# A change to a kernel

A Trainium2 kernel in raw Bass. Each change is traced through the code before it is run; then its result is given, and at the end why.

## The kernel

This version passes the check below. Parts that the changes do not touch are left out, as marked.

~~~python
from contextlib import ExitStack
import concourse.bass as bass
from concourse import mybir
F32 = mybir.dt.float32
I32 = mybir.dt.int32
BF16 = mybir.dt.bfloat16
ALU = mybir.AluOpType
ACT = mybir.ActivationFunctionType
AX = mybir.AxisListType
RMAX = bass.bass_isa.ReduceOp.max
P = 128
D = 64
GT = 4
BT = 8
BE = BT * P
W = 64
SLOTS = 4
# ... lines 18 to 22 left out
class Shapes:
    def __init__(self, n_nodes, n_edges, r0, r1):
        self.N, self.E, self.R0, self.R1 = n_nodes, n_edges, r0, r1
        self.NG = -(-n_nodes // (GT * P))
        self.NT = self.NG * GT
        self.NPAD = self.NT * P
        self.NWIN = max(self.NPAD, n_nodes + W)
        self.NREAL = -(-n_edges // BE)
        self.OVERLAP = self.NREAL * BE - n_edges
        self.ROUNDS = -(-self.NREAL // SLOTS)
        self.NB = self.ROUNDS * SLOTS
class Item:
    def __init__(self, i, k, slots, done, used):
        self.i, self.k, self.slots, self.done, self.used = i, k, slots, done, used
        self.slot, self.bank = k % slots, k % 2
        self.number = i * slots + k
    def exists(self, among=None):
        n = self.number
        return not isinstance(n, int) or (n >= 0 and (among is None or n < among))
    def first_use(self):
        return isinstance(self.number, int) and self.number < self.slots
    def count(self):
        return self.done + (self.k + 1)
    def slot_count(self, each):
        return (self.used + (self.k // self.slots + 1)) * each
    def back(self, lag):
        return Item(self.i, self.k - lag, self.slots, self.done, self.used)
def each_block(eng, sh, passes, step, drain=0, peeled=1, at_end=None):
    with eng.Fori(0, passes) as j:
        for i in range(peeled):
            done, used = eng.snap(j * sh.NB + i * SLOTS), eng.snap(j * sh.ROUNDS + i)
            for k in range(SLOTS):
                step(Item(i, k, SLOTS, done, used))
        with eng.Fori(peeled, sh.ROUNDS - 1) as i:
            done, used = eng.snap(j * sh.NB + i * SLOTS), eng.snap(j * sh.ROUNDS + i)
            for k in range(SLOTS):
                step(Item(i, k, SLOTS, done, used))
        done = eng.snap(j * sh.NB + (sh.NB - SLOTS))
        used = eng.snap(j * sh.ROUNDS + (sh.ROUNDS - 1))
        for k in range(SLOTS + drain):
# ... lines 63 to 82 stand in the diff
        @block.gpsimd
        def _(pool):
            nc.gpsimd.memset(m.ident[:, :], 0.0).then_inc(s_zero, 1)
            pool.wait_ge(s_zero, 1)
            nc.gpsimd.affine_select(out=m.ident[:, :], in_=m.ident[:, :], compare_op=ALU.not_equal, fill=1.0,
                                    base=0, pattern=[[-1, P]], channel_multiplier=1).then_inc(s_const, 1)
            nc.gpsimd.iota(m.iota[:, :], pattern=[[1, W]], base=0, channel_multiplier=0,
                           allow_small_or_imprecise_dtypes=True).then_inc(s_const, 1)
            nc.gpsimd.iota(m.lane[:, :], pattern=[[0, 1]], base=0, channel_multiplier=1,
                           allow_small_or_imprecise_dtypes=True).then_inc(s_const, 1)
# ... lines 93 to 99 stand in the diff
    loads_of = [4 * ((r > 0) + (n - r)) * 16 for n, r in zip(rows_of, real_of)]
    loaded = [sem(f"idx_loaded{q}") for q in range(2)]
    indexed, masked, turned = sem("idx_made"), sem("idx_masked"), sem("idx_turned")
    taken = [sem("idx_taken_v"), sem("idx_taken_s")]
    stored = [sem(f"idx_stored{q}") for q in range(2)]
    bounds, spans_ready = sem("idx_bounds"), sem("idx_spans")
# ... lines 106 to 258 stand in the diff
    eng.dma_start(dst[0:sh.N - whole * P, whole, :], dram[whole * P:sh.N, :]).then_inc(loaded, 16)
def layernorm_relu(nc, sem, sh, name, h, x, scratch, x_dram=None, h_dram=None):
    cleared, loaded, made, root, kept = (sem(f"{name}_{x}") for x in ("cleared", "loaded", "made", "root", "kept"))
    with ExitStack() as local:
        def sb(what):
            return local.enter_context(nc.sbuf_tensor(f"{name}_{what}", [P, sh.NT], F32))
        mean, var, std, rstd = sb("mean"), sb("var"), sb("std"), sb("rstd")
        wide = [P, sh.NT, D]
        with nc.Block() as block:
            @block.sync
            def _(sp):
                if x_dram is not None:
                    sp.wait_ge(cleared, 1)
                    load_nodes(sp, sh, x, x_dram, loaded)
                if h_dram is not None:
                    sp.wait_ge(made, 7)
                    sp.dma_start(h_dram.rearrange("(t p) d -> p t d", p=P), h[:, :, :]).then_inc(kept, 16)
                    sp.wait_ge(kept, 16)
            @block.vector
            def _(dve):
                v = nc.vector
                if x_dram is not None:
                    v.memset(x[:, sh.N // P:sh.NT, :], 0.0).then_inc(cleared, 1)
                    dve.wait_ge(loaded, 32)
                v.tensor_reduce(mean[:, :], x[:, :, :], AX.X, ALU.add).then_inc(made, 1)
                dve.wait_ge(made, 1)
                v.scalar_tensor_tensor(h[:, :, :], mean[:, :].unsqueeze(2).to_broadcast(wide), -1.0 / D, x[:, :, :],
                                       ALU.mult, ALU.add).then_inc(made, 1)
                dve.wait_ge(made, 2)
                v.tensor_tensor(scratch[:, :, :], h[:, :, :], h[:, :, :], ALU.mult).then_inc(made, 1)
                dve.wait_ge(made, 3)
                v.tensor_reduce(var[:, :], scratch[:, :, :], AX.X, ALU.add).then_inc(made, 1)
                dve.wait_ge(made, 4)
                v.tensor_scalar(std[:, :], var[:, :], 1.0 / D, LN_EPS, ALU.mult, ALU.add).then_inc(made, 1)
                dve.wait_ge(root, 1)
                v.reciprocal(rstd[:, :], std[:, :]).then_inc(made, 1)
                dve.wait_ge(made, 6)
                v.scalar_tensor_tensor(h[:, :, :], h[:, :, :], 0.0, rstd[:, :].unsqueeze(2).to_broadcast(wide),
                                       ALU.max, ALU.mult).then_inc(made, 1)
                dve.wait_ge(made, 7)
            @block.scalar
# ... lines 300 to 306 stand in the diff
    banks = n_rel // per_bank
    w_in, staged, turned, ht_ready, projected, rooted = (sem(f"{name}_{x}") for x in (
# ... lines 309 to 314 stand in the diff
            return local.enter_context(nc.sbuf_tensor(f"{name}_{what}", shape, F32))
        def psum(what, lanes, n):
            return [local.enter_context(nc.psum_tensor(f"{name}_{what}{q}", [lanes, 512], F32)) for q in range(n)]
        w = sb("w", [D, n_rel, D])
        w_root, b_root = sb("w_root", [D, D]), sb("b_root", [D, 1])
        h_tile = sb("h_tile", [P, 2, GT, D])
        ht = sb("ht", [D, 2, GT * P])
        rows = sb("rows", [P, 2, GT, n_rel, wide])
        ps_t = psum("ps_t", D, 2)
        ps_w = [psum(f"ps_w{u}", P, banks) for u in range(2)]
        ps_r = psum("ps_r", D, 2) if root is not None else None
        def columns(g):
            return bass.ds(g.number * (GT * P), GT * P)
        with nc.Block() as block:
            @block.sync
            def _(sp):
                sp.dma_start(w[:, :, :], weights.rearrange("r i o -> i r o")).then_inc(w_in, 16)
                if root is not None:
# ... lines 333 to 352 stand in the diff
                def turn(g):
                    if g.back(2).exists():
                        pe.wait_ge(ht_ready, g.back(2).count())
                    pe.wait_ge(staged, g.count())
                    hold(pe, m)
                    for u in range(GT):
                        last = nc.tensor.transpose(ps_t[g.slot][:, u * P:(u + 1) * P], h_tile[:, g.slot, u, :],
                                                   m.ident[:, :])
                    last.then_inc(turned, 1)
                def project(g):
                    pe.wait_ge(ht_ready, g.count())
                    if root is not None:
                        if g.back(2).exists():
# ... lines 366 to 369 left out
                    for u in range(GT):
                        if u >= 2 or g.back(1).exists():
                            pe.wait_ge(rows_ready, (g.done + g.k) * GT + (u - 1))
                        for b in range(banks):
                            last = nc.tensor.matmul(
                                ps_w[u % 2][b][:, 0:per_bank * D], ht[:, g.slot, u * P:(u + 1) * P],
                                w[:, b * per_bank:(b + 1) * per_bank, :].rearrange("i r o -> i (r o)"),
                                start=True, stop=True)
                        last.then_inc(projected, 1)
                def step(g):
                    if h is not None and g.exists(sh.NG):
# ... lines 381 to 387 stand in the diff
                    act.wait_ge(w_in, n_w)
                def copy_turned(g):
                    if g.back(2).exists():
                        act.wait_ge(projected, g.back(2).count() * GT)
                    if h is not None:
                        act.wait_ge(turned, g.count())
                        nc.scalar.copy(ht[:, g.slot, :], ps_t[g.slot][:, :]).then_inc(ht_ready, 1)
# ... lines 395 to 398 left out
                def copy_h(g):
                    if g.back(2).exists():
                        act.wait_ge(stored[g.slot], g.back(2).slot_count(16))
                    hold(act, m)
                    nc.scalar.copy(rows[:, g.slot, :, :, 0:D],
                                   h[:, bass.ds(g.number * GT, GT), :].unsqueeze(2).to_broadcast(
                                       [P, GT, n_rel, D])).then_inc(copies_ready, 1)
                def start_sums(g):
                    act.wait_ge(rooted, g.count())
                    hold(act, m)
                    nc.scalar.activation(m.sums[0:D, columns(g)], ps_r[g.slot][:, :], ACT.Identity,
                                         bias=b_root[:, :]).then_inc(sums_ready, 1)
                def step(g):
                    if g.exists(sh.NG):
                        copy_turned(g)
                        if with_h:
# ... lines 415 to 424 stand in the diff
                        dve.wait_ge(projected, (g.done + g.k) * GT + (u + 1))
                        for b in range(banks):
                            last = nc.vector.tensor_copy(
# ... lines 428 to 434 stand in the diff
    if t.back(2).exists():
        pool.wait_ge(used, t.back(2).count())
        hold(pool, m)
    nc.gpsimd.tensor_copy(slots[:, t.slot, :, :], source).then_inc(staged, 1)
def passes_of(eng, m):
    span = eng.value_load(m.span_i[0:1, 0:1], min_val=0, max_val=m.max_span)
    return eng.snap(span // W + 1)
def near_or_far(eng, m, program):
    place = eng.value_load(m.span_i[0:1, 1:2], min_val=0, max_val=m.max_place)
    with eng.If(place < P):
        program(True)
    with eng.Else():
        program(False)
def next_windows(nc, dve, sh, m, moved, j):
    nc.vector.tensor_scalar(m.base_f[:, :], m.base_f[:, :], float(W), float(sh.N), ALU.add, ALU.min
                            ).then_inc(moved, 1)
    nc.vector.tensor_scalar(m.base_i[:, :], m.base_i[:, :], W, sh.N, ALU.add, ALU.min).then_inc(moved, 1)
    dve.wait_ge(moved, (j + 1) * 2)
def first_windows(nc, sem, m, name):
    spread = sem(f"{name}_windows")
    with nc.Block() as block:
        @block.sync
        def _(sp):
            sp.dma_start(m.base_f[:, :], m.base_f_dram.rearrange("b a -> (b a)").partition_broadcast(P)
                         ).then_inc(spread, 16)
            sp.dma_start(m.base_i[:, :], m.base_i_dram.rearrange("b a -> a b")).then_inc(spread, 16)
            sp.wait_ge(spread, 32)
def attention_edges(nc, sem, sh, m, table, edge_attr):
    loaded = [sem(f"att_loaded{q}") for q in range(SLOTS)]
# ... lines 464 to 473 left out
    with ExitStack() as local:
        def sb(name, shape, dt=F32):
            return local.enter_context(nc.sbuf_tensor(name, shape, dt))
        def psum(name):
            return [local.enter_context(nc.psum_tensor(f"{name}{q}", [P, 512], F32)) for q in range(2)]
# ... lines 479 to 481 left out
        near = sb("att_near", [P, SLOTS, BT, D])
# ... lines 483 to 493 left out
        ps_turn, ps_spread = (local.enter_context(nc.psum_tensor(n, [P, 512], F32)) for n in ("ps_turn", "ps_spread"))
        ps_place = local.enter_context(nc.psum_tensor("ps_place", [P, BE], F32))
# ... lines 496 to 627 left out
                    def step(b):
                        for stage, lag in stages:
                            if b.back(lag).exists(sh.NB):
                                stage(b.back(lag))
# ... lines 632 to 696 left out
                    def step(b):
                        for stage, lag in stages:
                            if b.back(lag).exists(sh.NB):
                                stage(b.back(lag))
# ... lines 701 to 708 left out
        def sb(name, shape):
            return local.enter_context(nc.sbuf_tensor(name, shape, F32))
# ... lines 711 to 721 left out
            def _(sp):
                sp.wait_ge(w_zero, 1)
                sp.dma_start(w_raw[0:D, 0:D], fc1).then_inc(w_in, 16)
                sp.dma_start(w_raw[D:P, D:P], fc2).then_inc(w_in, 16)
            @block.gpsimd
            def _(pool):
                each_group(pool, sh, lambda g: stage_group(
                    nc, pool, sh, m, g, sums_tile,
                    m.sums[:, bass.ds(g.number * (GT * P), GT * P)].rearrange("f (t p) -> f t p", p=P), staged, turned))
# ... lines 731 to 759 left out
                def step(g):
                    for stage, lag in ((turn_sums, 0), (turn_pairs, 1), (mix, 2)):
                        if g.back(lag).exists(sh.NG):
                            stage(g.back(lag))
# ... lines 764 to 779 left out
                def step(g):
                    for stage, lag in ((copy_pairs, 1), (leaks, 2)):
                        if g.back(lag).exists(sh.NG):
                            stage(g.back(lag))
# ... lines 784 to 814 left out
                def step(g):
                    for stage, lag in ((neighbours, 0), (residual, 2)):
                        if g.back(lag).exists(sh.NG):
                            stage(g.back(lag))
                each_group(dve, sh, step, drain=2, peeled=2)
                dve.wait_ge(kept, sh.NG)
def relation_edges(nc, sem, sh, m, name, table):
    loaded = [sem(f"{name}_loaded{q}") for q in range(SLOTS)]
# ... lines 823 to 826 left out
    with ExitStack() as local:
        def sb(what, shape, dt=F32):
            return local.enter_context(nc.sbuf_tensor(f"{name}_{what}", shape, dt))
# ... lines 830 to 832 left out
        ps_sum = [local.enter_context(nc.psum_tensor(f"{name}_ps{q}", [D, 512], F32)) for q in range(2)]
# ... lines 834 to 836 left out
            def _(sp):
                def step(b):
                    if not b.first_use():
                        sp.wait_ge(summed, b.back(SLOTS).count())
                    sp.dma_start(rows[:, b.slot, :, :].rearrange("p a t -> p (a t)"),
                                 m.rows_dram[bass.ds(b.number, 1), :, :].rearrange("b p c -> p (b c)")
                                 ).then_inc(loaded[b.slot], 16)
                each_block(sp, sh, passes_of(sp, m), step, at_end=lambda j: sp.wait_ge(summed, (j + 1) * sh.NB))
# ... lines 845 to 873 left out
                def step(b):
                    if b.exists(sh.NB):
                        one_hot(b)
                    if b.back(1).exists():
                        add_sums(b.back(1))
# ... lines 879 to 882 left out
            def _(pe):
                def step(b):
                    pe.wait_ge(alike_ready, b.count())
                    pe.wait_ge(src_in[b.slot], b.slot_count(16 * BT))
                    if b.back(2).exists():
                        pe.wait_ge(added, b.back(2).count())
                    for t in range(BT):
                        last = nc.tensor.matmul(ps_sum[b.bank][:, 0:W], msg[:, b.slot, t, :], alike[:, b.slot, t, :],
                                                start=(t == 0), stop=(t == BT - 1))
                    last.then_inc(summed, 1)
                each_block(pe, sh, passes_of(pe, m), step)
def output(nc, sem, sh, m, x, out):
    staged, turned, ready, stored = (sem("out_" + x) for x in ("staged", "turned", "ready", "stored"))
    whole = sh.N // (GT * P)
    with ExitStack() as local:
        sums_tile = local.enter_context(nc.sbuf_tensor("sums_tile_out", [D, 2, GT, P], F32))
        ps = [local.enter_context(nc.psum_tensor(f"out_ps{q}", [P, 512], F32)) for q in range(2)]
        with nc.Block() as block:
            @block.gpsimd
            def _(pool):
                each_group(pool, sh, lambda g: stage_group(
                    nc, pool, sh, m, g, sums_tile,
                    m.sums[0:D, bass.ds(g.number * (GT * P), GT * P)].rearrange("f (t p) -> f t p", p=P), staged, turned))
            @block.tensor
            def _(pe):
                def step(g):
                    if g.back(2).exists():
                        pe.wait_ge(ready, g.back(2).count())
                    pe.wait_ge(staged, g.count())
                    hold(pe, m)
                    for u in range(GT):
                        last = nc.tensor.transpose(ps[g.slot][:, u * D:(u + 1) * D], sums_tile[:, g.slot, u, :],
                                                   m.ident[0:D, 0:D])
                    last.then_inc(turned, 1)
                each_group(pe, sh, step)
            @block.vector
            def _(dve):
                def step(g):
                    dve.wait_ge(turned, g.count())
                    xx = x[:, bass.ds(g.number * GT, GT), :]
                    nc.vector.tensor_tensor(xx, xx, ps[g.slot][:, 0:GT * D].rearrange("p (t d) -> p t d", d=D),
                                            ALU.add).then_inc(ready, 1)
                each_group(dve, sh, step)
            @block.sync
            def _(sp):
                def step(g):
                    sp.wait_ge(ready, g.count())
                    sp.dma_start(out[bass.ds(g.number * (GT * P), GT * P), :].rearrange("(t p) d -> p t d", p=P),
                                 x[:, bass.ds(g.number * GT, GT), :]).then_inc(stored, 16)
                each_group(sp, sh, step, groups=whole)
                sp.wait_ge(ready, sh.NG)
                tiles, dmas = sh.N // P, whole
                if tiles > whole * GT:
                    sp.dma_start(out[whole * GT * P:tiles * P, :].rearrange("(t p) d -> p t d", p=P),
                                 x[:, whole * GT:tiles, :]).then_inc(stored, 16)
                    dmas += 1
                if sh.N > tiles * P:
                    sp.dma_start(out[tiles * P:sh.N, :], x[0:sh.N - tiles * P, tiles, :]).then_inc(stored, 16)
                    dmas += 1
                sp.wait_ge(stored, 16 * dmas)
class Shared:
    pass
def build(nc, x, src, dst, edge_attr, type0, type1, w_rel, fc1, fc2, w1, root1, b1, w2, root2, b2, out):
    sh = Shapes(x.shape[0], src.shape[0], w_rel.shape[0], w1.shape[0])
    m = Shared()
    m.max_span = sh.N - 1
    m.max_place = sh.N * sh.R0
    m.rows_dram = nc.dram_tensor("edge_rows", (sh.NB, P, 4 * BT), I32, kind="Internal").ap()
    m.near_dram = nc.dram_tensor("edge_near", (sh.NB, BE), BF16, kind="Internal").ap()
    m.near_base_dram = nc.dram_tensor("near_base_int", (sh.NB, BT), I32, kind="Internal").ap()
    m.base_i_dram = nc.dram_tensor("base_int", (sh.NB, 1), I32, kind="Internal").ap()
    m.base_f_dram = nc.dram_tensor("base_float", (sh.NB, 1), F32, kind="Internal").ap()
    table0 = nc.dram_tensor("table0", (sh.NPAD, sh.R0, 2 * D), F32, kind="Internal").ap()
    table1 = nc.dram_tensor("table1", (sh.NPAD, sh.R1, D), F32, kind="Internal").ap()
    h_dram = nc.dram_tensor("h0", (sh.NPAD, D), F32, kind="Internal").ap()
    with ExitStack() as ctx:
        def sem(name):
            return ctx.enter_context(nc.semaphore(name))
        def sb(name, shape, dt=F32):
            return ctx.enter_context(nc.sbuf_tensor(name, shape, dt))
        m.held = sem("held")
        m.ident, m.ones, m.iota = sb("ident", [P, P]), sb("ones", [P, P]), sb("iota", [P, W])
        m.lane, m.ones_bf = sb("lane", [P, 1]), sb("ones_bf", [1, P], BF16)
        m.base_i, m.base_f = sb("base_i", [1, sh.NB], I32), sb("base_f", [P, sh.NB])
        m.span_i = sb("span_i", [1, 2], I32)
# ... lines 968 to 978 stand in the diff
        with nc.sbuf_tensor("h_b", wide, F32) as h_b, nc.sbuf_tensor("sq_b", wide, F32) as sq_b:
            reloaded = sem("reloaded")
            x_clear = sem("x_clear")
            with nc.Block() as block:
                @block.vector
                def _(dve):
                    nc.vector.memset(x_b[:, sh.N // P:sh.NT, :], 0.0).then_inc(x_clear, 1)
                @block.sync
                def _(sp):
                    sp.dma_start(h_b[:, :, :], h_dram.rearrange("(t p) d -> p t d", p=P)).then_inc(reloaded, 16)
                    sp.wait_ge(x_clear, 1)
                    load_nodes(sp, sh, x_b, x, reloaded)
                    sp.wait_ge(reloaded, 48)
            attention_output(nc, sem, sh, m, x_b, h_b, fc1, fc2)
            layernorm_relu(nc, sem, sh, "ln1", h_b, x_b, sq_b)
            first_windows(nc, sem, m, "conv1")
            relation_table(nc, sem, sh, m, "tab1", table1, w1, sh.R1, h=h_b, root=root1, bias=b1)
        relation_edges(nc, sem, sh, m, "conv1", table1)
        first_windows(nc, sem, m, "conv2")
        relation_table(nc, sem, sh, m, "tab2", table1, w2, sh.R1, root=root2, bias=b2)
        relation_edges(nc, sem, sh, m, "conv2", table1)
        output(nc, sem, sh, m, x_b, out)
_INS = ["x", "src", "dst", "edge_attr_64", "edge_type_10", "edge_type_8", "L0_gnn_relation_weight",
# ... lines 1002 to 1018 left out
~~~

## The check

Each version is built for the chip and then run in the instruction-level simulator with its race detector on. The run must end, and the outputs must be finite and agree with the reference within bounds. A version can fail by a data race, a semaphore race, a deadlock, NaN or inf, wrong values, a read of memory that it has not written, or a refusal by the build. The simulator fills memory that was never written with NaN and refuses most reads of bytes that still belong to an earlier tile. The race detector takes semaphore waits and drains, with what follows from them, as order. Queue order serves between TensorE's matmuls and transposes, except in the row-tile case below; on another engine it does not order a compute instruction's write after an earlier compute instruction's read, whatever the distance. It also counts as data races, when nothing orders them, two engines on one PSUM bank and 32-partition quadrant, reads included; two matmuls from different row tiles of one tiling mode into one bank and quadrant; and two Pool instructions in which different Q7 cores both read or both write the same 16 partitions, the cores being counted from each operand's start partition. A wait on an engine's compute instruction covers its earlier compute instructions. Most reads of SBUF or PSUM bytes last written under another tensor's name are refused, padding included.

## Change 1, to the kernel above

~~~diff
--- before.py
+++ after.py
@@ -63,20 +63,36 @@
             step(Item(sh.ROUNDS - 1, k, SLOTS, done, used))
         if at_end:
             at_end(j)
-def each_group(eng, sh, step, drain=0, peeled=1, groups=None):
+def each_group(eng, sh, step, drain=0, peeled=1, groups=None, between=None, pieces=0):
     n = sh.NG if groups is None else groups
     rounds = n // 2
     peeled = min(peeled, rounds - 1)
     for i in range(peeled):
         for k in range(2):
             step(Item(i, k, 2, i * 2, i))
-    if rounds - 1 > peeled:
-        with eng.Fori(peeled, rounds - 1) as i:
-            for k in range(2):
-                step(Item(i, k, 2, i * 2, i))
+    done = peeled
+    for piece in range(pieces + 1):
+        until = max(done, 1 + (rounds - 2) * (piece + 1) // (pieces + 1))
+        if until > done:
+            with eng.Fori(done, until) as i:
+                for k in range(2):
+                    step(Item(i, k, 2, i * 2, i))
+        done = until
+        if piece < pieces:
+            between(piece)
     last = rounds - 1
     for k in range(2 + n % 2 + drain):
         step(Item(last, k, 2, last * 2, last))
+class Beside:
+    def __init__(self, pieces):
+        self.pieces = pieces
+        self.before, self.piece, self.after = {}, {}, {}
+    def start(self, name):
+        self.before.get(name, lambda: None)()
+    def end(self, name):
+        self.after.get(name, lambda: None)()
+    def within(self, name):
+        return {"between": self.piece.get(name), "pieces": self.pieces}
 def constants(nc, sem, m):
     s_zero, s_const = sem("ident_zeroed"), sem("constants_ready")
     with nc.Block() as block:
@@ -93,7 +109,7 @@
             nc.gpsimd.memset(m.ones[:, :], 1.0).then_inc(s_const, 1)
             nc.gpsimd.memset(m.ones_bf[:, :], 1.0).then_inc(s_const, 1)
             pool.wait_ge(s_const, 5)
-def edge_indices(nc, sem, sh, m, src, dst, type0, type1):
+def edge_indices(nc, sem, sh, m, local, engines, src, dst, type0, type1):
     NG = -(-sh.NB // P)
     rows_of = [min(P, sh.NB - g * P) for g in range(NG)]
     real_of = [min(n, sh.NREAL - 1 - g * P) for g, n in enumerate(rows_of)]
@@ -106,153 +122,160 @@
     near_ready = sem("idx_near")
     span_lane, span_all_ready, span_int, spread = (sem("idx_" + x) for x in (
         "span_lane", "span_all", "span_int", "spread"))
-    with ExitStack() as local:
-        def sb(name, shape, dt):
-            return local.enter_context(nc.sbuf_tensor(name, shape, dt))
-        raws = [[sb(f"raw_{n}{q}", [P, BE], I32) for n in ("src", "dst", "type0", "type1")] for q in range(2)]
-        vals = [sb(f"val{q}", [P, 4, BE], F32) for q in range(2)]
-        turned_rows = [sb(f"rows_i{q}", [P, P, 4, BT], I32) for q in range(2)]
-        bmins, bmax = [sb(f"bmin{q}", [P, 1], F32) for q in range(2)], sb("bmax", [P, 1], F32)
-        span1, span_all = sb("span1", [P, 2], F32), sb("span_all", [P, 2], F32)
-        bmins_i = [sb(f"bmin_i{q}", [P, 1], I32) for q in range(2)]
-        spans = sb("spans", [P, 2, NG], F32)
-        tbase, tbases_i = sb("tbase", [P, BT], F32), [sb(f"tbase_i{q}", [P, BT], I32) for q in range(2)]
-        near, nears_bf = sb("near", [P, BE], F32), [sb(f"near_bf{q}", [P, BE], BF16) for q in range(2)]
-        ps = [local.enter_context(nc.psum_tensor(f"ps_turn{n}", [P, 4, P], F32)) for n in range(2)]
-        def take(eng, copy, g, t):
-            n = rows_of[g]
-            eng.wait_ge(turned, BT * g + t + 1)
-            rows_i = turned_rows[g % 2]
-            if g >= 2:
-                eng.wait_ge(stored[g % 2], 80 * (g // 2))
-            copy(rows_i[:, 0:n, 0:3, t], ps[t % 2][:, 0:3, 0:n].rearrange("p a b -> p b a")).then_inc(taken[t % 2], 1)
-            copy(rows_i[:, 0:n, 3, t].bitcast(F32), ps[t % 2][:, 3, 0:n]).then_inc(taken[t % 2], 1)
-        def take_all(eng, copy, g, first):
-            for t in range(first, BT, 2):
-                take(eng, copy, g, t)
-        with nc.Block() as block:
-            @block.sync
-            def _(sp):
-                def load(g):
-                    n, real = rows_of[g], real_of[g]
-                    if g >= 2:
-                        sp.wait_ge(indexed, 4 * (g - 1))
-                    for t, a in zip(raws[g % 2], (src, dst, type0, type1)):
-                        if real > 0:
-                            sp.dma_start(t[0:real, :], a[g * P * BE:(g * P + real) * BE].rearrange(
-                                "(b e) -> b e", e=BE)).then_inc(loaded[g % 2], 16)
-                        for row in range(real, n):
-                            sp.dma_start(t[row:row + 1, :], a[sh.E - BE:sh.E].rearrange("(b e) -> b e", e=BE)
-                                         ).then_inc(loaded[g % 2], 16)
-                def store(g):
-                    n, q = rows_of[g], g % 2
-                    sp.wait_ge(near_ready, 5 * (g + 1))
-                    sp.dma_start(m.near_dram[g * P:g * P + n, :], nears_bf[q][0:n, :]).then_inc(stored[q], 16)
-                    sp.dma_start(m.near_base_dram[g * P:g * P + n, :], tbases_i[q][0:n, :]).then_inc(stored[q], 16)
-                    sp.wait_ge(bounds, 2 * (g + 1))
-                    sp.dma_start(m.base_i_dram[g * P:g * P + n, :], bmins_i[q][0:n, :]).then_inc(stored[q], 16)
-                    sp.dma_start(m.base_f_dram[g * P:g * P + n, :], bmins[q][0:n, :]).then_inc(stored[q], 16)
-                    for s in taken:
-                        sp.wait_ge(s, BT * (g + 1))
-                    sp.dma_start(m.rows_dram[g * P:g * P + n, :, :].rearrange("b p c -> p b c"),
-                                 turned_rows[q][:, 0:n, :, :].rearrange("p b a t -> p b (a t)")
-                                 ).then_inc(stored[q], 16)
-                load(0)
-                for g in range(NG):
-                    if g + 1 < NG:
-                        load(g + 1)
-                    store(g)
-                for q in range(2):
-                    sp.wait_ge(stored[q], 80 * ((NG + 1 - q) // 2))
-                sp.dma_start(m.base_f[:, :], m.base_f_dram.rearrange("b a -> (b a)").partition_broadcast(P)
-                             ).then_inc(spread, 16)
-                sp.dma_start(m.base_i[:, :], m.base_i_dram.rearrange("b a -> a b")).then_inc(spread, 16)
-                sp.dma_start(m.near_base[:, :], m.near_base_dram.rearrange("(a b) t -> a (b t)", a=1)
-                             ).then_inc(spread, 16)
-                sp.wait_ge(spread, 48)
-            @block.vector
-            def _(dve):
-                v = nc.vector
-                v.memset(spans[:, :, :], 0.0).then_inc(spans_ready, 1)
-                dve.wait_ge(spans_ready, 1)
-                arrived = [0, 0]
-                for g in range(NG):
-                    n, q = rows_of[g], g % 2
-                    arrived[q] += loads_of[g]
-                    dve.wait_ge(loaded[q], arrived[q])
-                    if g >= 2:
-                        dve.wait_ge(turned, BT * (g - 1))
-                        dve.wait_ge(stored[q], 80 * (g // 2))
-                    r_src, r_dst, r_t0, r_t1 = (t[0:n, :] for t in raws[q])
-                    val, bmin, bmin_i, tbase_i, near_bf = vals[q], bmins[q], bmins_i[q], tbases_i[q], nears_bf[q]
-                    v.scalar_tensor_tensor(val[0:n, 0, :], r_src, float(sh.R0), r_t0, ALU.mult, ALU.add
-                                           ).then_inc(indexed, 1)
-                    v.scalar_tensor_tensor(val[0:n, 1, :], r_dst, float(sh.R0), r_t0, ALU.mult, ALU.add
-                                           ).then_inc(indexed, 1)
-                    v.scalar_tensor_tensor(val[0:n, 2, :], r_src, float(sh.R1), r_t1, ALU.mult, ALU.add
-                                           ).then_inc(indexed, 1)
-                    v.tensor_copy(val[0:n, 3, :], r_dst).then_inc(indexed, 1)
-                    dve.wait_ge(indexed, 4 * (g + 1))
-                    v.tensor_reduce(tbase[0:n, :], val[0:n, 3, :].rearrange("b (t p) -> b t p", p=P), AX.X, ALU.min
-                                    ).then_inc(near_ready, 1)
-                    v.tensor_reduce(bmax[0:n, :], val[0:n, 3, :], AX.X, ALU.max).then_inc(spans_ready, 1)
-                    dve.wait_ge(near_ready, 5 * g + 1)
-                    v.tensor_reduce(bmin[0:n, :], tbase[0:n, :], AX.X, ALU.min).then_inc(bounds, 1)
-                    dve.wait_ge(bounds, 2 * g + 1)
-                    v.tensor_copy(bmin_i[0:n, :], bmin[0:n, :]).then_inc(bounds, 1)
-                    v.tensor_scalar(tbase[0:n, :], tbase[0:n, :], float(sh.R0), float(sh.NPAD * sh.R0 - P),
-                                    ALU.mult, ALU.min).then_inc(near_ready, 1)
-                    dve.wait_ge(near_ready, 5 * g + 2)
-                    v.tensor_copy(tbase_i[0:n, :], tbase[0:n, :]).then_inc(near_ready, 1)
-                    v.tensor_tensor(near[0:n, :].rearrange("b (t p) -> b t p", p=P),
-                                    val[0:n, 1, :].rearrange("b (t p) -> b t p", p=P),
-                                    tbase[0:n, :].unsqueeze(2).to_broadcast([n, BT, P]), ALU.subtract
-                                    ).then_inc(near_ready, 1)
-                    dve.wait_ge(near_ready, 5 * g + 4)
-                    v.tensor_copy(near_bf[0:n, :], near[0:n, :]).then_inc(near_ready, 1)
-                    dve.wait_ge(spans_ready, 2 + 3 * g)
-                    v.tensor_tensor(spans[0:n, 0, g:g + 1], bmax[0:n, :], bmin[0:n, :], ALU.subtract
-                                    ).then_inc(spans_ready, 1)
-                    v.tensor_reduce(spans[0:n, 1, g:g + 1], near[0:n, :], AX.X, ALU.max).then_inc(spans_ready, 1)
-                    if g:
-                        take_all(dve, v.tensor_copy, g - 1, 0)
-                take_all(dve, v.tensor_copy, NG - 1, 0)
-                dve.wait_ge(spans_ready, 1 + 3 * NG)
-                v.tensor_reduce(span1[:, :], spans[:, :, :], AX.X, ALU.max).then_inc(span_lane, 1)
-                dve.wait_ge(span_all_ready, 1)
-                v.tensor_copy(m.span_i[:, :], span_all[0:1, :]).then_inc(span_int, 1)
-                dve.wait_ge(span_int, 1)
-            @block.scalar
-            def _(act):
-                for g in range(NG):
-                    take_all(act, nc.scalar.copy, g, 1)
-            @block.gpsimd
-            def _(pool):
-                g = NG - 1
-                pool.wait_ge(bounds, 2 * g + 1)
-                pool.wait_ge(spans_ready, 2 + 3 * g)
-                pool.wait_ge(near_ready, 5 * g + 1)
-                part = vals[g % 2][0:rows_of[g], 3, :]
-                nc.gpsimd.affine_select(out=part, in_=part, compare_op=ALU.is_ge, fill=-1.0,
-                                        base=real_of[g] * BE - sh.OVERLAP, pattern=[[1, BE]],
-                                        channel_multiplier=-BE).then_inc(masked, 1)
-                pool.wait_ge(span_lane, 1)
-                nc.gpsimd.partition_all_reduce(span_all[:, :], span1[:, :], P, RMAX).then_inc(span_all_ready, 1)
-            @block.tensor
-            def _(pe):
-                for g in range(NG):
-                    n = rows_of[g]
-                    pe.wait_ge(indexed, 4 * (g + 1))
-                    if g == NG - 1:
-                        pe.wait_ge(masked, 1)
-                    for t in range(BT):
-                        tile = BT * g + t
-                        if tile >= 2:
-                            pe.wait_ge(taken[t % 2], 2 * (tile // 2))
-                        for a in range(4):
-                            last = nc.tensor.transpose(ps[t % 2][:, a, 0:n], vals[g % 2][0:n, a, t * P:(t + 1) * P],
-                                                       m.ident[0:n, 0:n])
-                        last.then_inc(turned, 1)
+    def sb(name, shape, dt):
+        return local.enter_context(nc.sbuf_tensor(name, shape, dt))
+    raws = [[sb(f"raw_{n}{q}", [P, BE], I32) for n in ("src", "dst", "type0", "type1")] for q in range(2)]
+    vals = [sb(f"val{q}", [P, 4, BE], F32) for q in range(2)]
+    turned_rows = [sb(f"rows_i{q}", [P, P, 4, BT], I32) for q in range(2)]
+    bmins, bmax = [sb(f"bmin{q}", [P, 1], F32) for q in range(2)], sb("bmax", [P, 1], F32)
+    span1, span_all = sb("span1", [P, 2], F32), sb("span_all", [P, 2], F32)
+    bmins_i = [sb(f"bmin_i{q}", [P, 1], I32) for q in range(2)]
+    spans = sb("spans", [P, 2, NG], F32)
+    tbase, tbases_i = sb("tbase", [P, BT], F32), [sb(f"tbase_i{q}", [P, BT], I32) for q in range(2)]
+    near, nears_bf = sb("near", [P, BE], F32), [sb(f"near_bf{q}", [P, BE], BF16) for q in range(2)]
+    ps = [local.enter_context(nc.psum_tensor(f"ps_turn{n}", [P, 4, P], F32)) for n in range(2)]
+    def take(eng, copy, g, t):
+        n = rows_of[g]
+        eng.wait_ge(turned, BT * g + t + 1)
+        rows_i = turned_rows[g % 2]
+        if g >= 2:
+            eng.wait_ge(stored[g % 2], 80 * (g // 2))
+        copy(rows_i[:, 0:n, 0:3, t], ps[t % 2][:, 0:3, 0:n].rearrange("p a b -> p b a")).then_inc(taken[t % 2], 1)
+        copy(rows_i[:, 0:n, 3, t].bitcast(F32), ps[t % 2][:, 3, 0:n]).then_inc(taken[t % 2], 1)
+    def take_all(eng, copy, g, first):
+        for t in range(first, BT, 2):
+            take(eng, copy, g, t)
+    sp, dve, act, pool, pe = engines
+    v = nc.vector
+    work = Beside(NG + 1)
+    def load(g):
+        n, real = rows_of[g], real_of[g]
+        if g >= 2:
+            sp.wait_ge(indexed, 4 * (g - 1))
+        for t, a in zip(raws[g % 2], (src, dst, type0, type1)):
+            if real > 0:
+                sp.dma_start(t[0:real, :], a[g * P * BE:(g * P + real) * BE].rearrange(
+                    "(b e) -> b e", e=BE)).then_inc(loaded[g % 2], 16)
+            for row in range(real, n):
+                sp.dma_start(t[row:row + 1, :], a[sh.E - BE:sh.E].rearrange("(b e) -> b e", e=BE)
+                             ).then_inc(loaded[g % 2], 16)
+    def store(g):
+        n, q = rows_of[g], g % 2
+        sp.wait_ge(near_ready, 5 * (g + 1))
+        sp.dma_start(m.near_dram[g * P:g * P + n, :], nears_bf[q][0:n, :]).then_inc(stored[q], 16)
+        sp.dma_start(m.near_base_dram[g * P:g * P + n, :], tbases_i[q][0:n, :]).then_inc(stored[q], 16)
+        sp.wait_ge(bounds, 2 * (g + 1))
+        sp.dma_start(m.base_i_dram[g * P:g * P + n, :], bmins_i[q][0:n, :]).then_inc(stored[q], 16)
+        sp.dma_start(m.base_f_dram[g * P:g * P + n, :], bmins[q][0:n, :]).then_inc(stored[q], 16)
+        for s in taken:
+            sp.wait_ge(s, BT * (g + 1))
+        sp.dma_start(m.rows_dram[g * P:g * P + n, :, :].rearrange("b p c -> p b c"),
+                     turned_rows[q][:, 0:n, :, :].rearrange("p b a t -> p b (a t)")).then_inc(stored[q], 16)
+    def sync_before():
+        load(0)
+        if NG > 1:
+            load(1)
+    def sync_piece(g):
+        if g:
+            store(g - 1)
+            if g + 1 < NG:
+                load(g + 1)
+    def sync_after():
+        for q in range(2):
+            sp.wait_ge(stored[q], 80 * ((NG + 1 - q) // 2))
+        sp.dma_start(m.base_f[:, :], m.base_f_dram.rearrange("b a -> (b a)").partition_broadcast(P)
+                     ).then_inc(spread, 16)
+        sp.dma_start(m.base_i[:, :], m.base_i_dram.rearrange("b a -> a b")).then_inc(spread, 16)
+        sp.dma_start(m.near_base[:, :], m.near_base_dram.rearrange("(a b) t -> a (b t)", a=1)).then_inc(spread, 16)
+        sp.wait_ge(spread, 48)
+    def vector_before():
+        v.memset(spans[:, :, :], 0.0).then_inc(spans_ready, 1)
+        dve.wait_ge(spans_ready, 1)
+    def index(g):
+        n, q = rows_of[g], g % 2
+        dve.wait_ge(loaded[q], sum(loads_of[q:g + 1:2]))
+        if g >= 2:
+            dve.wait_ge(turned, BT * (g - 1))
+            dve.wait_ge(stored[q], 80 * (g // 2))
+        r_src, r_dst, r_t0, r_t1 = (t[0:n, :] for t in raws[q])
+        val, bmin, bmin_i, tbase_i, near_bf = vals[q], bmins[q], bmins_i[q], tbases_i[q], nears_bf[q]
+        v.scalar_tensor_tensor(val[0:n, 0, :], r_src, float(sh.R0), r_t0, ALU.mult, ALU.add
+                               ).then_inc(indexed, 1)
+        v.scalar_tensor_tensor(val[0:n, 1, :], r_dst, float(sh.R0), r_t0, ALU.mult, ALU.add
+                               ).then_inc(indexed, 1)
+        v.scalar_tensor_tensor(val[0:n, 2, :], r_src, float(sh.R1), r_t1, ALU.mult, ALU.add
+                               ).then_inc(indexed, 1)
+        v.tensor_copy(val[0:n, 3, :], r_dst).then_inc(indexed, 1)
+        dve.wait_ge(indexed, 4 * (g + 1))
+        v.tensor_reduce(tbase[0:n, :], val[0:n, 3, :].rearrange("b (t p) -> b t p", p=P), AX.X, ALU.min
+                        ).then_inc(near_ready, 1)
+        v.tensor_reduce(bmax[0:n, :], val[0:n, 3, :], AX.X, ALU.max).then_inc(spans_ready, 1)
+        dve.wait_ge(near_ready, 5 * g + 1)
+        v.tensor_reduce(bmin[0:n, :], tbase[0:n, :], AX.X, ALU.min).then_inc(bounds, 1)
+        dve.wait_ge(bounds, 2 * g + 1)
+        v.tensor_copy(bmin_i[0:n, :], bmin[0:n, :]).then_inc(bounds, 1)
+        v.tensor_scalar(tbase[0:n, :], tbase[0:n, :], float(sh.R0), float(sh.NPAD * sh.R0 - P),
+                        ALU.mult, ALU.min).then_inc(near_ready, 1)
+        dve.wait_ge(near_ready, 5 * g + 2)
+        v.tensor_copy(tbase_i[0:n, :], tbase[0:n, :]).then_inc(near_ready, 1)
+        v.tensor_tensor(near[0:n, :].rearrange("b (t p) -> b t p", p=P),
+                        val[0:n, 1, :].rearrange("b (t p) -> b t p", p=P),
+                        tbase[0:n, :].unsqueeze(2).to_broadcast([n, BT, P]), ALU.subtract
+                        ).then_inc(near_ready, 1)
+        dve.wait_ge(near_ready, 5 * g + 4)
+        v.tensor_copy(near_bf[0:n, :], near[0:n, :]).then_inc(near_ready, 1)
+        dve.wait_ge(spans_ready, 2 + 3 * g)
+        v.tensor_tensor(spans[0:n, 0, g:g + 1], bmax[0:n, :], bmin[0:n, :], ALU.subtract
+                        ).then_inc(spans_ready, 1)
+        v.tensor_reduce(spans[0:n, 1, g:g + 1], near[0:n, :], AX.X, ALU.max).then_inc(spans_ready, 1)
+    def vector_piece(g):
+        if g:
+            take_all(dve, v.tensor_copy, g - 1, 0)
+        if g < NG:
+            index(g)
+    def vector_after():
+        dve.wait_ge(spans_ready, 1 + 3 * NG)
+        v.tensor_reduce(span1[:, :], spans[:, :, :], AX.X, ALU.max).then_inc(span_lane, 1)
+        dve.wait_ge(span_all_ready, 1)
+        v.tensor_copy(m.span_i[:, :], span_all[0:1, :]).then_inc(span_int, 1)
+        dve.wait_ge(span_int, 1)
+    def scalar_piece(g):
+        if g:
+            take_all(act, nc.scalar.copy, g - 1, 1)
+    def gpsimd_piece(g):
+        if g == NG:
+            g -= 1
+            pool.wait_ge(bounds, 2 * g + 1)
+            pool.wait_ge(spans_ready, 2 + 3 * g)
+            pool.wait_ge(near_ready, 5 * g + 1)
+            part = vals[g % 2][0:rows_of[g], 3, :]
+            nc.gpsimd.affine_select(out=part, in_=part, compare_op=ALU.is_ge, fill=-1.0,
+                                    base=real_of[g] * BE - sh.OVERLAP, pattern=[[1, BE]],
+                                    channel_multiplier=-BE).then_inc(masked, 1)
+    def gpsimd_after():
+        pool.wait_ge(span_lane, 1)
+        nc.gpsimd.partition_all_reduce(span_all[:, :], span1[:, :], P, RMAX).then_inc(span_all_ready, 1)
+    def tensor_piece(g):
+        if not g:
+            return
+        g -= 1
+        n = rows_of[g]
+        pe.wait_ge(indexed, 4 * (g + 1))
+        if g == NG - 1:
+            pe.wait_ge(masked, 1)
+        for t in range(BT):
+            tile = BT * g + t
+            if tile >= 2:
+                pe.wait_ge(taken[t % 2], 2 * (tile // 2))
+            for a in range(4):
+                last = nc.tensor.transpose(ps[t % 2][:, a, 0:n], vals[g % 2][0:n, a, t * P:(t + 1) * P],
+                                           m.ident[0:n, 0:n])
+            last.then_inc(turned, 1)
+    work.before = {"sync": sync_before, "vector": vector_before}
+    work.piece = {"sync": sync_piece, "vector": vector_piece, "scalar": scalar_piece, "gpsimd": gpsimd_piece,
+                  "tensor": tensor_piece}
+    work.after = {"sync": sync_after, "vector": vector_after, "gpsimd": gpsimd_after}
+    return work
 def load_nodes(eng, sh, dst, dram, loaded):
     whole = sh.N // P
     eng.dma_start(dst[:, 0:whole, :], dram[0:whole * P, :].rearrange("(t p) d -> p t d", p=P)).then_inc(loaded, 16)
@@ -300,7 +323,8 @@
             def _(act):
                 act.wait_ge(made, 5)
                 nc.scalar.activation(std[:, :], std[:, :], ACT.Sqrt).then_inc(root, 1)
-def relation_table(nc, sem, sh, m, name, table, weights, n_rel, h=None, with_h=False, root=None, bias=None):
+def relation_table(nc, sem, sh, m, name, table, weights, n_rel, h=None, with_h=False, root=None, bias=None,
+                   beside=None):
     wide = (2 * D) if with_h else D
     off = wide - D
     per_bank = n_rel // 2 if n_rel * D > 512 else n_rel
@@ -309,6 +333,7 @@
         "weights", "staged", "turned", "ht", "projected", "rooted"))
     sums_ready, rows_ready, copies_ready = (sem(f"{name}_{x}") for x in ("sums", "rows", "copies"))
     stored = [sem(f"{name}_stored{q}") for q in range(2)]
+    beside = beside or Beside(0)
     n_w = 16 * (1 if root is None else 3)
     with ExitStack() as local:
         def sb(what, shape):
@@ -333,20 +358,27 @@
                     sp.dma_start(w_root[:, :], root).then_inc(w_in, 16)
                     sp.dma_start(b_root[:, :], bias.rearrange("(o a) -> o a", a=1)).then_inc(w_in, 16)
                 def step(g):
+                    g = g.back(1)
+                    if not g.exists():
+                        return
                     sp.wait_ge(rows_ready, g.count() * GT)
                     if with_h:
                         sp.wait_ge(copies_ready, g.count())
                     sp.dma_start(table[columns(g), :, :].rearrange("(t p) r d -> p t (r d)", p=P),
                                  rows[:, g.slot, :, :, :].rearrange("p t r d -> p t (r d)")
                                  ).then_inc(stored[g.slot], 16)
-                each_group(sp, sh, step)
+                beside.start("sync")
+                each_group(sp, sh, step, drain=1, **beside.within("sync"))
                 sp.wait_ge(stored[0], 16 * ((sh.NG + 1) // 2))
                 sp.wait_ge(stored[1], 16 * (sh.NG // 2))
+                beside.end("sync")
             if h is not None:
                 @block.gpsimd
                 def _(pool):
                     each_group(pool, sh, lambda g: stage_group(
-                        nc, pool, sh, m, g, h_tile, h[:, bass.ds(g.number * GT, GT), :], staged, turned))
+                        nc, pool, sh, m, g, h_tile, h[:, bass.ds(g.number * GT, GT), :], staged, turned),
+                        **beside.within("gpsimd"))
+                    beside.end("gpsimd")
             @block.tensor
             def _(pe):
                 pe.wait_ge(w_in, n_w)
@@ -381,7 +413,7 @@
                         turn(g)
                     if g.back(1).exists():
                         project(g.back(1))
-                each_group(pe, sh, step, drain=1)
+                each_group(pe, sh, step, drain=1, **beside.within("tensor"))
             @block.scalar
             def _(act):
                 if root is not None:
@@ -415,10 +447,13 @@
                             copy_h(g)
                     if root is not None and g.back(1).exists():
                         start_sums(g.back(1))
-                each_group(act, sh, step, drain=1 if root is not None else 0)
+                each_group(act, sh, step, drain=1 if root is not None else 0, **beside.within("scalar"))
             @block.vector
             def _(dve):
                 def step(g):
+                    g = g.back(1)
+                    if not g.exists():
+                        return
                     if g.back(2).exists():
                         dve.wait_ge(stored[g.slot], g.back(2).slot_count(16))
                     for u in range(GT):
@@ -428,7 +463,9 @@
                                 rows[:, g.slot, u, b * per_bank:(b + 1) * per_bank, off:wide],
                                 ps_w[u % 2][b][:, 0:per_bank * D].rearrange("p (r o) -> p r o", o=D))
                         last.then_inc(rows_ready, 1)
-                each_group(dve, sh, step)
+                beside.start("vector")
+                each_group(dve, sh, step, drain=1, peeled=2, **beside.within("vector"))
+                beside.end("vector")
 def hold(eng, m):
     eng.sem_inc(m.held)
 def stage_group(nc, pool, sh, m, t, slots, source, staged, used):
@@ -968,11 +1005,13 @@
         m.near_base = sb("near_base", [1, sh.NB * BT], I32)
         wide = [P, sh.NT, D]
         constants(nc, sem, m)
-        edge_indices(nc, sem, sh, m, src, dst, type0, type1)
-        with nc.sbuf_tensor("x_a", wide, F32) as x_a, nc.sbuf_tensor("h_a", wide, F32) as h_a, \
-                nc.sbuf_tensor("sq_a", wide, F32) as sq_a:
-            layernorm_relu(nc, sem, sh, "ln0", h_a, x_a, sq_a, x_dram=x, h_dram=h_dram)
-            relation_table(nc, sem, sh, m, "tab0", table0, w_rel, sh.R0, h=h_a, with_h=True)
+        with nc.sbuf_tensor("h_a", wide, F32) as h_a:
+            with nc.sbuf_tensor("x_a", wide, F32) as x_a, nc.sbuf_tensor("sq_a", wide, F32) as sq_a:
+                layernorm_relu(nc, sem, sh, "ln0", h_a, x_a, sq_a, x_dram=x, h_dram=h_dram)
+            with ExitStack() as local:
+                engines = (nc.sync, nc.vector, nc.scalar, nc.gpsimd, nc.tensor)
+                indices = edge_indices(nc, sem, sh, m, local, engines, src, dst, type0, type1)
+                relation_table(nc, sem, sh, m, "tab0", table0, w_rel, sh.R0, h=h_a, with_h=True, beside=indices)
         m.sums = sb("sums", [P, sh.NWIN])
         attention_edges(nc, sem, sh, m, table0, edge_attr)
         x_b = sb("x_b", wide)
~~~

### Trace

1. The diff in order.
   - `each_group` gains `between` and `pieces`, cutting the middle loop into ranges. `Beside` is a new holder of callbacks.
   - `edge_indices` loses its own `ExitStack` and `Block` and becomes callbacks over `raws`, `vals`, `turned_rows`, `ps` and the `idx_*` semaphores.
   - In `relation_table` the sync and vector steps run one item late (`g.back(1)`, `drain=1`, vector `peeled=2`), and all five engines take pieces.
   - `build` puts `h_a` outermost, frees `x_a` and `sq_a`, and runs the indices inside `tab0`.

2. Trips of `each_group` with pieces=0: `until = max(done, 1 + (rounds - 2))`, that is rounds-1, the old bound. For rounds=10 and pieces=3 (illustrative sizes; the shapes are not printed): untils are 3, 5, 7, 9, so the ranges are 1-2, 3-4, 5-6, 7-8, then last=9. Nothing is skipped or repeated. On vector, done starts at 2 and the first range is only 2. All callers without pieces have `between` None, never called because `piece < pieces` is false.

3. Does the lag pick wrong items? At i=0, k=0, number is -1 and the step returns. At i, k=0, `back(1)` gives k=-1: number 2i-1, slot 1, count 2i, `slot_count(16)` = 16·i. Slot 1 holds items 1, 3, ..., 2i-1, which is i of them, so it agrees. The last round with n even has k=0, 1, 2, ending at n-1; with n odd it has k=0..3, ending at 2·rounds = n-1. Both ends are right.

4. Why `peeled=2` on vector: in a loop whose item number is not a Python int `exists()` is always true, so `g.back(1).back(2)` at i=1, k=0 would be item -1. With i=0 and 1 in Python, the first symbolic item is 3, whose back(2) is 1, with count (i-1)·16 = 16 at i=2. Sync only asks for `back(1)`, which at i=1 is item 1. No false wait arises.

5. Can the node work deadlock around a piece? At a cut after round r: pool has staged to 2r-1; PE has turned to 2r-1 and projected to 2r-2; ACT has copied to 2r-1; vector and sync have done to 2r-2. PE's last wait, `rows_ready, (g.done + g.k) * GT + (u - 1)`, concerns item 2r-2, issued by vector before its cut. ACT's `copy_h` for 2r-1 wants the store of 2r-3, already issued by sync. Vector's 2r-2 wants the store of 2r-4. Every wait before a cut is fed from before the same cut, and the lag is what makes it so.

6. Vector has two peeled rounds, so a cut at r=1 comes later for it, after item 2. Piece 0 needs nothing from vector on the others: `tensor_piece(0)` returns, and sync, scalar and gpsimd do nothing. Piece 1 at r=1 would block, since PE waits for `indexed` while vector waits for `projected` of item 1. That needs `(rounds-2)*2 < NG+2`, with NG in 128-block groups. For 10 rounds the left is 16 and NG would have to exceed 14. The node and edge counts are not printed, so this remains a size condition, unlikely for ordinary shapes.

7. Index work, trip by trip.
   - Piece 0: vector `index(0)`, with loads 0 and 1 issued before.
   - Piece 1: PE transposes group 0 on `indexed >= 4`; vector takes t=0, 2, 4, 6 and ACT the odd ones; vector then runs `index(1)`; sync does `store(0)`, which wants `near_ready >= 5`, `bounds >= 2` and each `taken >= 8`, then `load(2)` on `indexed >= 4`.
   - Piece 2: `index(2)` wants turned ≥ 8 and `stored[0]` ≥ 80, both from piece 1.
   - Piece NG: gpsimd masks group NG-1 after bounds, spans and near of that group, PE waits for `masked`, and sync stores the last group.
   
   The chain only points to the same or earlier pieces. `sum(loads_of[q:g + 1:2])` equals the old running `arrived[q]`.

8. Does moving `take_all(g-1)` before `index(g)` open a race? `index(g)` writes `vals[q]`; PE's reads of group g-2 are covered by `turned >= 8(g-1)`. Single buffers: `tbase` and `bmax` are rewritten after `indexed >= 4(g+1)`, which covers vector's earlier readers. `near` is rewritten after `near_ready >= 5g+2`, later than the previous span reduce. The take writes `turned_rows[g % 2]` behind `stored[g % 2] >= 80(g//2)`.

9. Could other increments meet a shared wait? `loaded[q]` is raised by `load(g+1)` only after index(g-1) saw its full count. `stored[q]` receives group g only after `near_ready >= 5(g+1)`, behind index(g)'s wait for all 80 per earlier group. This respects the Trainium skill's DMA page: only the full multiple of 16 per DMA says the data landed.

10. PSUM together: `ps` has two [P,4,P] F32 tensors, 2 KiB each, 2 banks. For ten relations (640 columns over 512), per_bank is 5 and banks is 2: `ps_t` 2 plus `ps_w` 4. The total is 8, with `ps_r` absent. Eight banks is what the Trainium skill's PSUM page gives, so the fit is exact. Index transposes and projections never share a bank, and `ps[0]` is read only by vector, `ps[1]` only by ACT, each with PE held by `taken`.

11. SBUF: raws, vals and turned_rows are 32 KiB each, near and the bf16 pair 8, about 104 KiB. `tab0` adds 40 KiB of `rows` and about 9 more, plus NT·256 B for `h_a`. At NT=80 that is near 173 KiB plus constants and bases, under 208. The later phase with three wide tensors and `sums` grows at 1280 B per tile, so NT cannot be very large. An exact total cannot be formed.

12. Freed bytes: the memory of `x_a` and `sq_a` goes to new tensors after the layernorm Block. Raws are written by DMA, `spans` by memset, and partial groups read only `0:n`. `h_a` stays live under its name. No stale read is visible.

13. Tail: sync waits for both stored groups, then spreads bases and waits for 48. Pool's `partition_all_reduce` waits for `span_lane`, which vector raises after all projected items, hence after the last pool staging copy. `affine_select` and the staging copies all start at partition 0, so Q7 cores do not cross. The `engines` handles are used only inside the matching engine's function, where `nc.vector` and the like already issue.

14. Weighing: the riskiest change is the mutual waiting at cuts. It is closed by the one-item lag on sync and vector (step 5), leaving only the small-rounds condition of step 6 and an SBUF total not fully formable. A pass is forecast.

Verdict before the run: it passes the check (chance of passing: 86 in 100).

### Result

The version passed the check.

## Why change 1 passed

A near version deadlocked:

~~~text
DeadlockException: Deadlock detected!
simulate(): machine quiescent with 48 timeline(s) still parked — deadlock:
  core 0 I-1281: parked on SemWait { wait: SyncWait { sync_type: semaphore, id: 112, ant_name: Some("idx_turned"), wait_mode: sem_ge_imm, wait_value: Some(4), wait_reg: None }, receive_overhead_ns: 8 }
  core 0 I-1633: parked on SemWait { wait: SyncWait { sync_type: semaphore, id: 128, ant_name: Some("tab0_projected"), wait_mode: sem_ge_reg, wait_value: None, wait_reg: Some("DVE_tmp_1630") }, receive_overhead_ns: 7 }
[cut]
~~~

From that version to this one:

~~~diff
--- before.py
+++ after.py
@@ -73,5 +73,5 @@
     done = peeled
     for piece in range(pieces + 1):
-        until = peeled + (rounds - 1 - peeled) * (piece + 1) // (pieces + 1)
+        until = max(done, 1 + (rounds - 2) * (piece + 1) // (pieces + 1))
         if until > done:
             with eng.Fori(done, until) as i:
@@ -359,4 +359,7 @@
                     sp.dma_start(b_root[:, :], bias.rearrange("(o a) -> o a", a=1)).then_inc(w_in, 16)
                 def step(g):
+                    g = g.back(1)
+                    if not g.exists():
+                        return
                     sp.wait_ge(rows_ready, g.count() * GT)
                     if with_h:
@@ -366,5 +369,5 @@
                                  ).then_inc(stored[g.slot], 16)
                 beside.start("sync")
-                each_group(sp, sh, step, **beside.within("sync"))
+                each_group(sp, sh, step, drain=1, **beside.within("sync"))
                 sp.wait_ge(stored[0], 16 * ((sh.NG + 1) // 2))
                 sp.wait_ge(stored[1], 16 * (sh.NG // 2))
@@ -449,4 +452,7 @@
             def _(dve):
                 def step(g):
+                    g = g.back(1)
+                    if not g.exists():
+                        return
                     if g.back(2).exists():
                         dve.wait_ge(stored[g.slot], g.back(2).slot_count(16))
@@ -459,5 +465,5 @@
                         last.then_inc(rows_ready, 1)
                 beside.start("vector")
-                each_group(dve, sh, step, **beside.within("vector"))
+                each_group(dve, sh, step, drain=1, peeled=2, **beside.within("vector"))
                 beside.end("vector")
 def hold(eng, m):
~~~

The easiest place to break is a cut, where every engine stops node work and runs its index piece. The tensor step runs `project(g.back(1))`, so at a cut entering round r it has projected only up to item 2r-2. Vector and sync now start with `g = g.back(1)` and `drain=1`, so before that cut they need nothing beyond item 2r-2. Vector's `peeled=2` keeps its `g.back(2)` off item -1. `max(done, 1 + (rounds - 2) * ...)` keeps its cuts where the others have theirs, wherever these are at 2 or later.

The near version lacked the lag. Vector waited for item 2r-1 on `tab0_projected` before its piece. That matches I-1633, a register wait; the item is not printed, but 2r-1 is likely. Piece 0 did no harm, because the tensor piece returns at once. In piece 1 the tensor engine turned t=0 and t=1, then likely stopped on `pe.wait_ge(taken[t % 2], 2 * (tile // 2))` for tile 2, i.e. 2 on `taken[0]`, raised only by vector's unreached take. The scalar engine had taken t=1 and waited for t=3: `BT * g + t + 1` = 4, exactly I-1281. The deciding rule comes from the code: waits before a cut need producers before the same cut, where the producer's piece waits for the waiter's piece.

On a chip. No chip run of this version is shown, and a pass in the simulator leaves that open.

The trace in hindsight. The forecast was right. Step 5 decided it: it set the tensor engine at item 2r-2 and named the one-item lag as what feeds every wait before the same cut. Steps 2 to 4 recount correctly, including untils 3, 5, 7, 9 and the first symbolic item 3.

Steps 6, 10 and 11 rested on illustrative or unprinted shapes: rounds, NG, ten relations, NT. Step 12 rested on a presumed reuse of freed bytes, and step 13 on the engine handles acting alike. The pass settles the short-rounds doubt of step 6, the PSUM and SBUF fits and the handles for the tested shapes only. Smaller node counts with many edge groups are not run.

To carry over. When side work is inserted at cuts of pipelined loops on several engines, list the last item each engine has finished at the cut. Check that no engine waits before its cut for an item that another produces only after its own, and that differing `peeled` counts keep the cuts aligned.
